# A change to a kernel

A Trainium2 kernel in Tile. Each change is traced through the code before it is run; then its result is given, and at the end why.

## The inputs

From the reference program:

~~~python
kernel_name = 'mk_cond_seq_d2_seqx_r2_6e005e'
~~~

The reference program's inputs, by name, type and shape:

~~~text
x: float32 [2, 2048, 512]
cond_1024: float32 [2, 512]
mask_BxSxSx11_ik0: int32 [2, 2048, 2048, 11]
L0_cond_Wq: float32 [512, 512]
L0_cond_bq: float32 [512]
L0_cond_Wk: float32 [512, 512]
L0_cond_bk: float32 [512]
L0_cond_Wv: float32 [512, 512]
L0_cond_bv: float32 [512]
L0_cond_Wo: float32 [512, 512]
L0_cond_bo: float32 [512]
L0_cond_Wln1: float32 [512, 1024]
L0_cond_bln1: float32 [1024]
L0_cond_Wln2: float32 [512, 1024]
L0_cond_bln2: float32 [1024]
L0_cond_W1: float32 [512, 2048]
L0_cond_b1: float32 [2048]
L0_cond_W2: float32 [2048, 512]
L0_cond_b2: float32 [512]
L1_cond_W_self: float32 [512, 1024]
L1_cond_b_self: float32 [512]
L1_cond_w_bias: float32 [11]
L1_cond_b_bias: float32 []
L1_cond_Wq: float32 [2, 512, 512]
L1_cond_bq: float32 [2, 512]
L1_cond_Wk: float32 [2, 512, 512]
L1_cond_bk: float32 [2, 512]
L1_cond_Wout: float32 [2, 16, 32, 512]
L1_cond_bout: float32 [2, 512]
~~~

## The kernel

This version passes the check below. Parts that the changes do not touch are left out, as marked.

~~~python
import math
from collections import deque
from contextlib import ExitStack, contextmanager
import concourse.bass as bass
import concourse.tile as tile
from concourse import mybir
from concourse.bass import ds, ts
from concourse.masks import make_identity
from concourse._compat import with_exitstack
F32 = mybir.dt.float32
F32R = mybir.dt.float32r
F16 = mybir.dt.float16
# ... lines 13 to 18 left out
DRAM = bass.MemoryType.DRAM
P = 128
B, S, D = 2, 2048, 512
KC = D // P
H, HD = 16, 32
# ... lines 24 to 26 left out
NT = S // P
TB = 512
NTB = S // TB
NU = NTB * NT // 2
VC = 1 + 2 * HD
M = 20
# ... lines 33 to 36 left out
SCALE = 1.0 / math.sqrt(HD)
TOP = 14 * math.log(2.0) / SCALE
EPS = 1e-5
# ... lines 40 to 45 stand in the diff
    __slots__ = ("index", "engine", "calls", "kind", "cost", "after", "deps", "left", "next",
                 "start", "wait", "port", "behind", "last")
def region(ap, home):
# ... lines 49 to 80 left out
        self.before = last.all if last is not None else ()
class Order:
    LATENCY = {"PE": dict(PE=0, ACT=230, DVE=290, POOL=270, SP=100),
# ... lines 84 to 90 left out
        self.data = 0.0
# ... lines 92 to 95 left out
    def add(self, engine, call, name, args, kw):
# ... lines 97 to 111 left out
        c, op.after = cost(engine, name, outs[0], ins, kw)
# ... lines 113 to 115 left out
        def wait(other, read=False):
            if other is op:
                return
            if other.engine == engine and not other.after:
                late = self.LATENCY[engine][engine] if read else 0
            else:
                late = self.LATENCY[other.engine][engine] + other.after
# ... lines 123 to 150 left out
    def together(self, engine):
        op = self.bundle = Op()
        op.engine, op.calls, op.cost, op.deps, op.start = engine, [], 0, {}, None
        op.port, op.behind, op.last = False, None, None
        op.index = len(self.ops)
        self.ops.append(op)
        yield
        self.bundle = None
    def flush(self):
# ... lines 160 to 162 left out
        def ready(op):
            t = max((d.start + late + (d.wait if late else 0) for d, late in op.deps.items()),
                    default=0.0)
            heapq.heappush(pend[op.engine], (t, op.index, op))
        def port(op):
            if not op.port:
                return 0.0
            late = op.engine == "POOL" and self.owner is not None and self.owner.engine == "DVE"
# ... lines 171 to 184 left out
        while len(done) < len(self.ops):
# ... lines 186 to 216 left out
            if op.after:
                late = 0.0 if e == "SP" else 690.0
# ... lines 219 to 244 left out
SWITCH = {"PE": 90.0, "ACT": 1283.0}
def kind(engine, name, args, ins):
    if engine == "PE":
        wide = ins[0].dtype not in (F16, BF16)
        return F32 if wide else SHORT if math.prod(c for _, c in args[0].ap[1:]) < 128 else HALF
# ... lines 250 to 264 left out
def cost(engine, name, out, ins, kw):
# ... lines 266 to 271 left out
        after = total / row * (9 + row / 24.5) / 16
        return (470.0, DONE + after) if engine == "SP" else (1040.0, DONE + 690.0 + after)
    pointers = sum(math.prod(c for _, c in a.ap[1:]) == 1 for a in ins) if n > 1 else 0
    n_in = max([n] + [math.prod(c for _, c in a.ap[1:]) for a in ins])
    psum = any(getattr(a.tensor, "space", None) == PSUM for a in ins)
# ... lines 277 to 282 stand in the diff
    if engine == "POOL":
        return (36 + 0.83 * n, 0.0) if not ins else (161 + 0.833 * n, 0.0) \
            if name == "tensor_scalar" else (146 + (1.89 if out.dtype != F32R else 2.1) * n, 0.0)
    fast = name in ("tensor_copy", "tensor_scalar", "memset") and not psum
    return 66 + (0.525 if fast else 1.05) * n_in + 60 * min(pointers, 2), 0.0
class Engine:
    def __init__(self, order, name, engine):
        self.order, self.name, self.engine = order, name, engine
    def __getattr__(self, name):
        call = getattr(self.engine, name)
        if not self.order.on:
            return call
        return lambda *args, **kw: self.order.add(self.name, call, name, args, kw)
class Slots:
    def __init__(self, order, pool, plan):
        self.order, self.pool, self.plan, self.turn = order, pool, plan, {}
    def __call__(self, tag, shape, dtype, name):
# ... lines 300 to 303 left out
        self.order.home[t.tensor.name] = slot
        return t
def places():
    w = lambda *ranges: [f"w{i}" for a, b in ranges for i in range(a, b)]
    h = lambda *ranges: [f"h{i}" for a, b in ranges for i in range(a, b)]
    el = [f"el{i}" for i in range(4)]
    q = [f"q{i}" for i in range(3)]
# ... lines 311 to 340 stand in the diff
    return plan
@with_exitstack
def transformer_then_graph_attention(
# ... lines 344 to 346 left out
):
    nc = tc.nc
    const = ctx.enter_context(tc.tile_pool(name="const", bufs=1))
    dram = ctx.enter_context(tc.tile_pool(name="dram", bufs=1, space=DRAM))
    sb_pool = ctx.enter_context(tc.tile_pool(name="slots", bufs=1))
    ps_pool = ctx.enter_context(tc.tile_pool(name="banks", bufs=1, space=PSUM))
    ident = const.tile([P, P], F32, name="ident", tag="ident")
    make_identity(nc, ident)
    order = Order(tc)
    T, V, A, G, Q = (Engine(order, n, e) for n, e in (
        ("PE", nc.tensor), ("DVE", nc.vector), ("ACT", nc.scalar), ("POOL", nc.gpsimd),
# ... lines 358 to 364 stand in the diff
        return const.tile(shape, dtype, name=name, tag=name)
    def load(t, src):
        Q.dma_start(out=t, in_=src)
        return t
    def copy(eng, dst, src):
        if eng is A:
            A.copy(dst, src)
        elif eng is G:
            G.tensor_scalar(dst, src, 1.0, 0.0, ALU.mult, ALU.add)
        else:
            V.tensor_copy(dst, src)
    def split(hi, lo, src, eh, el):
        copy(eh, hi, src)
        el.tensor_tensor(lo, src, hi if hi.dtype == F16 else hi.bitcast(F32), ALU.subtract)
    def mm3(acc, lh, ll, rh, rl, start, stop):
        T.matmul(acc, lhsT=lh, rhs=rh, start=start, stop=False)
        T.matmul(acc, lhsT=lh, rhs=rl, start=False, stop=False)
        T.matmul(acc, lhsT=ll, rhs=rh, start=False, stop=stop)
    kpf = lambda w: w.rearrange("(k p) f -> p k f", p=P)
    eps = fixed([P, 1], "eps")
    G.memset(eps, EPS)
# ... lines 386 to 397 stand in the diff
    x1_dram = [dram.tile([TB, D], F32, name=f"x1_{i}", tag=f"x1_{i}") for i in range(B * NTB)]
    x2_dram = [dram.tile([TB, D], F32, name=f"x2_{i}", tag=f"x2_{i}") for i in range(B * NTB)]
    lab_dram = [dram.tile([P, 4 * M], F32, name=f"lab_{i}", tag=f"lab_{i}") for i in range(B * NT)]
    w_dram = [[dram.tile([P, 2 * KC * P], F32, name=f"w_{n}_{g}", tag=f"w_{n}_{g}")
               for g in range(NG)] for n in range(2)]
    vmul_dram = dram.tile([1, D], F32, name="vmul_row", tag="vmul_row")
    cond_dram = dram.tile([B, D], F32, name="cond_row", tag="cond_row")
    row_dram = [dram.tile([P, 32], F16, name=f"row_{n}", tag=f"row_{n}") for n in range(4)]
# ... lines 406 to 409 left out
    order.on = True
    cond_t = load(fixed([P, KC, B], "cond_t"), condT)
    bln = [load(fixed([P, 2 * KC], f"bln{i}"), bc) for i, bc in enumerate((bln1C, bln2C))]
    bqk = fixed([P, 2, KC], "bqk")
# ... lines 414 to 442 left out
    def up():
        n_up[0] += 1
        return bank("up", [P, TB], F32, f"up_{n_up[0]}")
    def late():
        n_up[0] += 1
        return bank("late", [P, TB], F32, f"late_{n_up[0]}")
    def misc():
# ... lines 450 to 508 left out
        Q.dma_start(out=w_dram[n][g], in_=t.bitcast(F32).rearrange("p v k c -> p (v k c)"))
    w_first = [split_weights(n, 0, "wg_a") for n in range(2)]
    w_v, vmul = [], []
    def value_weights():
# ... lines 513 to 520 left out
        A.activation(bnd, bound, AF.Sqrt, scale=1024.0)
# ... lines 522 to 530 left out
        Q.dma_start(out=vmul_dram, in_=mag[0:1])
        vmul.append(load(fixed([P, KC], "vmul"), vmul_dram.rearrange("o (g p) -> p (o g)", p=P)))
        V.tensor_scalar(bnd, part[:, 1].bitcast(F32), 2.0 ** 13, None, ALU.mult)
        V.tensor_tensor(bv_b, bv_b, bnd, ALU.mult)
        for v in range(2):
            w_v.append([sb("wv", [P, 2, D], F32R, f"wv_{v}_{i}") for i in range(2)])
        for k in range(KC):
            V.tensor_tensor(w_vr[:, k], w_vr[:, k], bnd, ALU.mult)
            split(w_v[0][k // 2][:, k % 2], w_v[1][k // 2][:, k % 2], w_vr[:, k], A, G)
# ... lines 540 to 547 left out
    def statistics(src, n, name, mv=None, rs=None):
        mv = sb("mv", [P, n, 2], F32, f"mv_{name}") if mv is None else mv
        rs = sb("rstd", [P, n], F32, f"rs_{name}") if rs is None else rs
        for i in range(n):
            st = sb("bn", [P, 6], F32, f"st_{name}_{i}")
            V.bn_stats(st, src(i))
            V.bn_aggr(mv[:, i, :], st)
            yield mv, rs
        A.activation(rs, mv[:, :, 1], AF.Sqrt, bias=eps)
# ... lines 557 to 563 stand in the diff
        else:
            mv, rs = stats
        for t in range(4):
            r = xt[t // 2][:, t % 2, :]
            V.tensor_scalar(r, r, mv[:, t, 0:1], rs[:, t:t + 1], ALU.subtract, ALU.mult)
            if t % 2:
                yield
        for c in range(KC):
            pt = ps()
            for t in range(4):
                T.transpose(pt[:, ts(t, P)], xt[t // 2][:, t % 2, ts(c, P)], ident)
            A.activation(pt, pt, AF.Identity, bias=mods[:, ln, KC + c, b:b + 1],
                         scale=mods[:, ln, c, b:b + 1])
            split(hi(c), lo(c), pt, A, V)
            yield HOLD if c == 0 else None
# ... lines 579 to 583 left out
        return [[sb(f"h{v}{p}", [P, TB], F32R, f"h{v}_{b}_{tb}_{c}{name}") for c in range(KC)]
                for v in "hl"]
    def first_norm(b, tb, ps, xt, fast, to, stats=None):
# ... lines 587 to 593 stand in the diff
            else:
                for c in range(KC):
                    Q.dma_start(out=h_dram[b][tb][v, c], in_=to[b, tb][v][c].bitcast(F32))
    def reload(b, tb, to, name):
        to[b, tb] = features(b, tb, 0, name)
        for c in range(KC):
            for v in range(2):
                Q.dma_start(out=to[b, tb][v][c].bitcast(F32), in_=h_dram[b][tb][v, c])
    def project(b, tb, ps, hi, lo, fast, groups=range(NG), values=True):
# ... lines 603 to 606 left out
        def product(operands):
            while side and not fast:
                aside()
                yield None
            pp = ps()
            for k in range(KC):
                lh, ll, rh, rl = operands(k)
                for v, (a, c) in enumerate(((lh, rh), (lh, rl), (ll, rh))):
                    T.matmul(pp, lhsT=a, rhs=c, start=(k == 0 and v == 0),
                             stop=(k == KC - 1 and v == 2))
                    if fast and (3 * k + v) % 2:
                        aside()
                        yield pp
                if not fast:
                    yield pp
        def scaled(w, g, pp):
            A.activation(pp, pp, AF.Identity, bias=bqk[:, w, g:g + 1], scale=qk_scale[:, w, g:g + 1])
        def finish_q(g, pp, dst):
            scaled(0, g, pp)
            o2 = sb("qk2", [P, 2, TB], F16, f"q2_{b}_{tb}_{g}")
            def one():
                split(o2[:, 0, :], o2[:, 1, :], pp, A, V)
                Q.dma_start(out=dst, in_=o2)
            side.append(one)
        def finish_k(g, pp, dst):
            scaled(1, g, pp)
            o2 = sb("qk2", [P, 2, TB], F16, f"k2_{b}_{tb}_{g}")
            k1 = sb("uf", [P, TB // 2], F32, f"uf_{b}_{tb}_{g}")
            u2 = sb("u2", [P, 2, TB // 2], F16, f"u2_{b}_{tb}_{g}")
            first, second = pp[:, 0:TB // 2], pp[:, TB // 2:TB]
            def one():
                A.copy(k1, first)
                split(o2[:, 0, :], o2[:, 1, :], pp, A, V)
                Q.dma_start(out=dst, in_=o2)
            def two():
                V.tensor_tensor(second, second, k1, ALU.subtract)
            def three():
                split(u2[:, 0], u2[:, 1], second, A, V)
                Q.dma_start(out=ud_dram[b][:, ts(g, P), ts(tb, TB // 2)]
                            .rearrange("v p t -> p v t"), in_=u2)
            side.extend((one, two, three))
        for g in groups:
            for w in range(2):
                if fast:
                    wg = w_first[w]
                else:
                    wg = sb("wg", [P, 2, KC, P], F32R, f"wg_{b}_{tb}_{g}_{w}")
                    Q.dma_start(out=wg.bitcast(F32).rearrange("p v k c -> p (v k c)"),
                                in_=w_dram[w][g])
                wgh, wgl = ([wg[:, v, k, :] for k in range(KC)] for v in range(2))
                for pp in product(lambda k: (wgh[k], wgl[k], hi[k], lo[k])):
                    yield
                dst = qk_dram[b][w][:, ts(g, P), ts(tb, TB)].rearrange("v p t -> p v t")
                (finish_k if w else finish_q)(g, pp, dst)
                yield
# ... lines 662 to 667 stand in the diff
            def low():
                V.tensor_tensor(vs[:, :, 1 + HD:VC], v3, vs[:, :, 1:1 + HD], ALU.subtract)
                Q.dma_start(out=v_dram[b][tb * TB + t * P:tb * TB + (t + 1) * P, :],
                            in_=vs.rearrange("p h c -> p (h c)"))
            side.extend((high, low))
        for t in range(4 if values else 0):
            for pp in product(lambda k: (hi[k][:, ts(t, P)], lo[k][:, ts(t, P)],
# ... lines 675 to 677 left out
            V.tensor_tensor(pp, pp, bv_b, ALU.add)
            finish_v(t, pp)
# ... lines 680 to 683 left out
    KS = 3 * HD + 2
# ... lines 685 to 687 left out
    def stacks(i):
# ... lines 689 to 691 left out
        if i == 0:
            ust.append(sb("w14", [3 * HD, 2, 2, TB], F16, "ust"))
        ones = sb("ones", [2, TB], F16, f"ones_{i}")
        G.memset(ones, ONE)
        for j in range(2):
            for a in range(2):
                Q.dma_start(out=kst[i][3 * HD:KS, j, a], in_=ones)
    top_c = fixed([P, 1], "top_c")
    G.memset(top_c, TOP / ONE)
# ... lines 701 to 712 stand in the diff
    def load_queries(n, j):
        b, h = heads[n]
        put(qst[n % 2][:, j].rearrange("p a t -> p (a t)"),
            qk_dram[b][0][:, ts(h, HD), ts(j, 2 * TB)], 2)
    def load_keys(n, j):
        b, h = heads[n]
        put(kst[n % 3][:, j].rearrange("p a t -> p (a t)"),
            qk_dram[b][1][:, ts(h, HD), ts(j, 2 * TB)], 1)
    def load_differences(n, j, both=False):
        b, h = heads[n]
        t = slice(j * TB, (j + 1 + both) * TB)
        put(ust[0][:, n % 2].rearrange("p j t -> p (j t)")[:, t], ud_dram[b][:, ts(h, HD), t], 1)
    def load_values(b, g):
        va[b, g] = [sb("va" if i < 2 else "va_rest", [P, min(VT, NT - VT * i), 4 * VC], F16,
                       f"va_{b}_{g}_{i}") for i in range(-(-NT // VT))]
        for i, t in enumerate(va[b, g]):
# ... lines 729 to 734 stand in the diff
        n, t, half = piece(m)
        mxs[m, c] = bank(f"mx{c}", [P, TB], F32, f"mx{c}_{m}")
        T.matmul(mxs[m, c], lhsT=qst[n % 2][0:3 * HD, t // 8, t % 8 // 4, ts(t % 4, P)],
                 rhs=ust[0][:, n % 2, half] if c else kst[n % 3][0:3 * HD, half, :, 0:TB // 2],
                 start=True, stop=True)
    def magnitude(m):
        ab = sb("ab", [P, TB], F32, f"ab_{m}")
        A.activation(ab, mxs.pop((m, 1)), AF.Relu)
        mxs[m] = ab
    def largest(m):
# ... lines 745 to 748 left out
        V.tensor_tensor_reduce(out=sums, in0=mxs.pop((m, 0)), in1=mxs.pop(m), scale=1.0,
                               scalar=-3.4e38, op0=ALU.add, op1=ALU.max,
                               accum_out=m2s[n][:, t, half:half + 1])
    def largest_rows(n, j):
# ... lines 753 to 756 left out
        A.activation(m3, m1, AF.Identity, bias=top_c, scale=-1.0 / ONE)
        A.copy(hl[:, 0:8], m3)
        G.tensor_tensor(hl[:, 8:16], m3, hl[:, 0:8], ALU.subtract)
# ... lines 760 to 762 left out
        Q.dma_start(out=rd, in_=tr)
        Q.dma_start(out=qst[n % 2][3 * HD:KS, j].rearrange("v i t -> v (i t)")
                    .rearrange("v (j a c) -> v j a c", a=4, c=32),
                    in_=rd.rearrange("(a v j) c -> v j a c", a=4, v=4)[0:2])
    def scores(i):
        n, qb, kt = i // (2 * NU), i // 2 % NU // 8, i % 16
        sts[i] = bank("st", [P, TB], F32, f"st_{i}")
        T.matmul(sts[i], lhsT=kst[n % 3][:, kt // 8, kt % 8 // 4, ts(kt % 4, P)],
                 rhs=qst[n % 2][:, qb // 2, qb % 2], start=True, stop=True)
    def shares(u):
        return SHARES[0 if u < (H - 2) * NU else 1 if u < N - NU else 2]
    def exponents(i):
        u = i // 2
# ... lines 776 to 788 stand in the diff
        g, hh = h // 4, h % 4
        eh, el = ehs[u // EQ % 3][:, u % EQ], els.pop(u)
# ... lines 791 to 796 stand in the diff
                v = va[b, g][kt // VT][:, kt % VT, hh * VC:(hh + 1) * VC]
                for q in range(4):
                    qs = slice(a * TB + q * P, a * TB + (q + 1) * P)
                    T.matmul(av[:, q, 0:VC], lhsT=eh[:, qs], rhs=v,
# ... lines 801 to 809 stand in the diff
        rec = av[:, :, VC]
        V.reciprocal(rec, av[:, :, 0])
        V.tensor_tensor(o, o, rec.unsqueeze(2).to_broadcast([P, 4, HD]), ALU.mult)
        Q.dma_start(
            out=o_dram[b][g][ts(qb, TB), ts(hh, HD)].rearrange("(t p) f -> p t f", p=P), in_=o)
    def loads(u):
        n, i = u // NU, u % NU
        if n + 2 < len(heads):
# ... lines 818 to 823 left out
        if n % 4 == 3 and n + 1 < len(heads) and i == 1:
            b, h = heads[n + 1]
# ... lines 826 to 836 left out
                pass
    def attend(n, work=None):
        for u in range(n * NU, (n + 1) * NU):
# ... lines 840 to 847 stand in the diff
                    pair_scores(m + 1, 1)
                    pair_scores(m + 1, 0)
# ... lines 850 to 858 stand in the diff
            loads(u)
            if work is not None:
                order.gate = gates.get(u - 2)
                work.step()
                order.gate = None
    wo = {}
    def output_weights():
        for g in range(NG):
            t = wo[g] = sb("wo", [P, 2, D], F32R, f"wo_{g}")
            r = load(sb("xr", [P, D], F32, f"wo_raw_{g}"), Wo[ts(g, P), :])
            G.tensor_scalar(r, r, vmul[0][:, g:g + 1], None, ALU.mult)
            yield
            split(t[:, 0], t[:, 1], r, A, V)
            yield
    def output(ps, b, groups, bo_b, tail=""):
        ng = len(groups)
        def loaded(t):
            i, r = b * NTB + t // 4, ts(t % 4, P)
            ob = sb("ob" + tail, [P, ng, P], F32, f"ob_{b}_{groups[0]}_{t}")
            for k, g in enumerate(groups):
                Q.dma_start(out=ob[:, k, :], in_=o_dram[b][g][ts(t, P), :])
            xr = sb("xr", [P, D], F32, f"xr_{b}_{groups[0]}_{t}")
            Q.dma_start(out=xr, in_=x[b, ts(t, P), :] if 0 in groups else x1_dram[i][r, :])
            return ob, xr
        new = loaded(0)
        yield
        for t in range(NT):
            i, r = b * NTB + t // 4, ts(t % 4, P)
            ob, xr = new
            pt = ps()
            for k in range(ng):
                T.transpose(pt[:, ts(k, P)], ob[:, k, :], ident)
# ... lines 891 to 893 left out
            o2 = sb("oo2" + tail, [P, 2, ng, P], F32R, f"oo2_{b}_{groups[0]}_{t}")
            A.copy(o2[:, 0], pv)
            V.tensor_tensor(o2[:, 1], pv, o2[:, 0].bitcast(F32), ALU.subtract)
            if t + 1 < NT:
                new = loaded(t + 1)
            yield
            pp = ps()
            for k in range(ng):
                w = wo[groups[k]]
                mm3(pp, o2[:, 0, k, :], o2[:, 1, k, :], w[:, 0], w[:, 1], k == 0, k == ng - 1)
                if k < ng - 1:
                    yield
            V.tensor_tensor(xr, pp, xr, ALU.add)
            Q.dma_start(out=x1_dram[i][r, :], in_=xr)
            yield
    def later_setup(ps):
        for oc in range(2 * KC):
            w = load(sb("ob", [P, KC, P], F32, f"wln2_{oc}"), kpf(Wln2)[:, :, ts(oc, P)])
            yield
            yield from modulation(1, oc, lambda k: w[:, k, :], ps())
        bself_c = load(fixed([P, KC], "bself_c"), bselfC)
        for b in range(B):
            G.tensor_copy(qb_c[:, b, :, 1], bself_c)
        for fc in range(KC):
            w = load(sb("ob", [P, KC, P], F32, f"wsq_{fc}"), kpf(WselfT[D:2 * D])[:, :, ts(fc, P)])
            yield
            pq = ps()
            for k in range(KC):
                T.matmul(pq[:, 0:B], lhsT=w[:, k, :], rhs=cond_t[:, k, :], start=(k == 0),
# ... lines 923 to 925 left out
        for b in range(B):
            pr = ps()
            for fc in range(KC):
                T.matmul(pr[0:2, ts(fc, P)], lhsT=qb_c[:, b, fc, :], rhs=ident, start=True,
                         stop=True)
            row = sb("xr", [1, D], F32, f"cond_row_{b}")
            V.tensor_copy(row, pr[0:1, :])
# ... lines 933 to 939 stand in the diff
        yield
        hi, lo = h2[i] = [], []
        def new(to, name):
# ... lines 943 to 949 stand in the diff
        pair_scores(m, 1)
        pair_scores(m, 0)
# ... lines 952 to 957 left out
        for i, _ in enumerate(work):
# ... lines 959 to 964 left out
    def norm(tb):
        xt = x_first[tb] if tb < 2 else load_x(0, tb, "x_a")
        return first_norm(0, tb, up, xt, True, h1)
    def some(tb, groups, values, ps=up):
        return project(0, tb, ps, *h1[0, tb], True, groups, values)
# ... lines 970 to 972 left out
    for _ in range(7):
# ... lines 974 to 992 left out
    for j in range(2):
        for m in range(NT // 2 if j == 0 else NT, NT + j * NT):
            first_largest(m)
# ... lines 996 to 1006 stand in the diff
        pair_scores(NU, 1 - c)
    def rest_of(b, groups):
        for tb in range(NTB):
            reload(b, tb, h1, f"_{groups[0]}")
            yield
            yield from project(b, tb, misc, *h1.pop((b, tb)), False, groups, False)
    mv1, rs1 = fixed([P, NT, 2], "mv_all"), fixed([P, NT], "rs_all")
    def second_statistics():
        for tb in range(NTB):
            xt = load_x(1, tb, "x")
            yield
            for i in range(4):
                st = sb("bn", [P, 6], F32, f"st_b_{tb}_{i}")
                V.bn_stats(st, xt[i // 2][:, i % 2, :])
                V.bn_aggr(mv1[:, tb * 4 + i, :], st)
                yield
    def second_batch():
        A.activation(rs1, mv1[:, :, 1], AF.Sqrt, bias=eps)
        V.reciprocal(rs1, rs1)
        for tb in range(NTB):
            xt = load_x(1, tb, "x")
            yield
            yield from first_norm(1, tb, misc, xt, False, h1,
                                  (mv1[:, tb * 4:tb * 4 + 4], rs1[:, tb * 4:tb * 4 + 4]))
            yield from project(1, tb, misc, *h1.pop((1, tb)), False)
    def to_half():
        yield from rest_of(0, (1,))
        others = second_statistics()
        for i, _ in enumerate(rest_of(0, (2, 3))):
# ... lines 1036 to 1038 left out
        for _ in others:
            pass
        yield from second_batch()
    def from_half():
        yield from later_setup(misc)
# ... lines 1044 to 1050 stand in the diff
            if n:
                work.rest()
            work = Background(works[n]())
# ... lines 1054 to 1061 stand in the diff
    def ps_h():
        n_up[0] += 1
        return bank("ph", [P, TB], F32, f"ph_{n_up[0]}")
    po = [bank(n, [P, TB], F32, f"po_{n}") for n in ("s0", "s1", "s2", "x0")]
# ... lines 1066 to 1068 left out
    def mlp_weights():
        n = 0
        for j in range(NFC // 2):
# ... lines 1072 to 1082 left out
            for to, w in ((w1h, w1[0]), (w1l, w1[1]), (w2h, w2[0]), (w2l, w2[1])):
                to.append(w)
            for a in range(2):
                k2 = slice(2 * a, 2 * a + 2)
                for h_, l_, src in (
# ... lines 1088 to 1090 left out
                    r = load(sb("wr", list(h_.shape), F32, f"wr_{n}"), src)
                    split(h_, l_, r, A, V if n % 2 else G)
                    n += 1
            yield
    def labels():
# ... lines 1096 to 1098 left out
        for b in range(B):
# ... lines 1100 to 1120 left out
            for t in range(NT):
# ... lines 1122 to 1125 left out
                cv = sb("cvt", [P, 2, 2, M], F32, f"cvt_{i}")
# ... lines 1127 to 1130 left out
                oo = sb("oo", [P, 2, 2, M], F32, f"oo_{i}")
# ... lines 1132 to 1136 left out
    NCH = 2 * HM // P
# ... lines 1138 to 1145 left out
    def folded():
# ... lines 1147 to 1153 left out
        def spill(dst, shape, src, eh, el):
            n_f[0] += 1
            both = sb("fs", [shape[0], 2, *shape[1:]], F32R, f"fs_{n_f[0]}")
            for v in range(2):
                t = both[:, v]
                if v == 0:
                    hi = t
                    copy(eh, t, src)
                else:
                    el.tensor_tensor(t, src, hi.bitcast(F32), ALU.subtract)
                Q.dma_start(out=dst(v), in_=t.bitcast(F32))
        gbq = load(fixed([P, 2, KC], "gbq"), gbqC)
        gy = fixed([P, 2, KC, B, 2], "gy")
        for d in range(2):
            for c in range(KC):
                w = fw(kpf(gWqT[d])[:, :, ts(c, P)])
                pk = misc()
                for fc in range(KC):
                    n_f[0] += 1
                    r = load(sb("ws", [P, D], F32, f"ws_{n_f[0]}"), WselfN[ts(fc, P), :])
                    T.matmul(pk, lhsT=w[:, fc, :], rhs=r, start=(fc == 0), stop=(fc == KC - 1))
                t = sb("ft", [P, D], F32, f"ft_{d}_{c}")
                A.copy(t, pk)
                Q.dma_start(out=gt_dram[d][c], in_=t)
                yield
                pk = misc()
                for fc in range(KC):
                    T.matmul(pk[:, 0:2 * B], lhsT=w[:, fc, :], rhs=qb_c[:, :, fc, :],
                             start=(fc == 0), stop=(fc == KC - 1))
# ... lines 1183 to 1188 stand in the diff
        for b in range(B):
            V.tensor_scalar(gate[:, b:b + 1], gsum[:, b * NT:b * NT + 1], 0.0, None, ALU.not_equal)
            pt = misc()
            T.matmul(pt[0:1, 0:P], lhsT=gate[:, b:b + 1], rhs=ident, start=True, stop=True)
            V.tensor_copy(g40[0:1, b, :], pt[0:1, 0:M])
            x2t = fw(x2_dram[b * NTB][0:P, :])
            px = misc()
            for c in range(KC):
                T.transpose(px[:, ts(c, P)], x2t[:, ts(c, P)], ident)
            V.tensor_copy(x40[:, :, b, :], px.rearrange("p (c t) -> p c t", c=KC)[:, :, 0:M])
            yield
        gbk = load(fixed([P, 2, KC], "gbk"), gbkC)
        km = load(fixed([P, 4], "km"), kmask)
        rows = [sb("fv", [2, D], F32, f"rows_{b}") for b in range(B)]
# ... lines 1203 to 1209 stand in the diff
            pk = misc()
            for k in range(KC):
                T.matmul(pk[:, 0:B * M], lhsT=w[:, k, :],
                                 rhs=x40[:, k].rearrange("p b m -> p (b m)"),
                                 start=(k == 0), stop=False)
            for b in range(B):
                T.matmul(pk[:, b * M:(b + 1) * M], lhsT=rows[b][:, ts(fc, P)],
                                 rhs=g40[:, b, :], start=False, stop=(b == B - 1))
            V.tensor_copy(kv[:, fc].rearrange("p b m -> p (b m)"), pk[:, 0:B * M])
            yield
        for d in range(2):
            kbd = [sb("kbd", [P, B, 4, M], F32, f"kbd_{d}_{c}") for c in range(KC)]
            for c in range(KC):
                w = fw(kpf(gWkT[d])[:, :, ts(c, P)])
                pk = misc()
                for k in range(KC):
                    T.matmul(pk[:, 0:B * M], lhsT=w[:, k, :],
                                     rhs=kv[:, k].rearrange("p b m -> p (b m)"),
                                     start=(k == 0), stop=(k == KC - 1))
                kh = sb("kh", [P, B, M], F32, f"kh_{d}_{c}")
                V.tensor_scalar(kh.rearrange("p b m -> p (b m)"), pk[:, 0:B * M],
                                gbk[:, d, c:c + 1], SCALE, ALU.add, ALU.mult)
                for b in range(B):
                    V.tensor_tensor(kbd[c][:, b], kh[:, b, :].unsqueeze(1).to_broadcast([P, 4, M]),
                                    km.unsqueeze(2).to_broadcast([P, 4, M]), ALU.mult)
                yield
            for k in range(KC):
                w = fw(gt_dram[d].rearrange("c p f -> p c f")[:, :, ts(k, P)])
                for half in range(2):
                    pk = misc()
                    for c in range(2):
                        T.matmul(pk[:, ts(c, B * NR)], lhsT=w[:, 2 * half + c, :],
                                 rhs=kbd[2 * half + c].rearrange("p b h m -> p (b h m)"),
# ... lines 1243 to 1274 left out
    def graph_weights():
        gm = load(fixed([P, NCH, HC], "gm"), gmask)
        for b in range(B):
            for c in range(NQ):
# ... lines 1279 to 1287 left out
                for v in range(2):
                    u = slice(c * NB, min((c + 1) * NB, 2 * KC))
                    Q.dma_start(out=t[v][:, 0:u.stop - u.start].bitcast(F32),
                                      in_=gq_dram[b][v][:, u, :])
                    gq[b][v].append(t[v])
                yield
            if b == 0:
                for c in range(2):
                    for v in range(2):
                        t = weight([P, 2, D], f"wx_{v}_{c}")
                        Q.dma_start(out=t.bitcast(F32), in_=wx_dram[v][:, ts(c, 2), :])
                        wx.append(t)
                    yield
            if b == 0:
                t = [weight([P, NCH, HC, HD], f"gv_{v}") for v in range(2)]
            else:
                t = sb("w8", [P, 2, NCH, HC, HD], F32R, "gv_1")
                t = [t[:, v] for v in range(2)]
            for v in range(2):
                gc = load(sb("gc", [P, NCH, HD], F32, f"gc_{b}_{v}"),
                          gv_dram[b][v].rearrange("h d m f -> (h d m) f")
                          .rearrange("(c p) f -> p c f", p=P))
                V.tensor_tensor(t[v], gc.unsqueeze(2).to_broadcast([P, NCH, HC, HD]),
                                gm.unsqueeze(3).to_broadcast([P, NCH, HC, HD]), ALU.mult)
                gv[b].append(t[v])
            yield
    b2_b = load(sb("b2", [P, D], F32, "b2_b"), b2.partition_broadcast(P))
    out_work = output(misc, 1, (NG - 1,), None, "_b")
# ... lines 1316 to 1318 left out
    next(w_work)
    fold_work, graph_work = folded(), graph_weights()
    last_exp = gates[N - 1]
# ... lines 1322 to 1328 stand in the diff
            g2 = gs.pop(fc)
            for t in range(4):
                mm3(po[t], g2[0][:, ts(t, P)], g2[1][:, ts(t, P)], w2h[fc // 2][:, fc % 2, :],
                    w2l[fc // 2][:, fc % 2, :], fc == 0, fc == NFC - 1)
        def residual(t):
            rt = load(sb("res", [P, D], F32, f"res_{i}_{t}"), x1_dram[i][ts(t, P), :])
            G.tensor_tensor(rt, rt, b2_b, ALU.add)
            return rt
        for fc in range(NFC):
# ... lines 1338 to 1341 left out
            for k in range(KC):
                mm3(ph, w1h[fc // 2][:, k, f], w1l[fc // 2][:, k, f], hi[k], lo[k],
                    k == 0, k == KC - 1)
            if fc == NFC - 1 and nxt is not None:
                for _ in nxt:
# ... lines 1347 to 1349 left out
            gf = sb("gf", [P, TB], F32, f"gf_{i}_{fc}")
            order.gate = last_exp
            last_gelu = A.activation(gf, ph, AF.Gelu, bias=b1_c[:, fc:fc + 1])
            order.gate = None
            g2 = gs[fc] = g2_t[:, fc % 2, 0], g2_t[:, fc % 2, 1]
            split(g2[0], g2[1], gf, V, V)
            if nxt is not None and held is None:
                held = next(nxt, None)
# ... lines 1358 to 1402 left out
        Q.dma_start(out=rows[0:1, b, :], in_=cond_dram[b:b + 1])
        Q.dma_start(out=rows[1:4, b, :], in_=brows)
# ... lines 1405 to 1410 left out
    def graph_load(i):
        b, t = i // NT, i % NT
        x2t = load(sb("x2t", [P, D], F32, f"x2_{i}"), x2_dram[i // 4][ts(i % 4, P), :])
        oo = sb("oos", [P, 2, 2, M], F32, f"oo2_{i}")
        Q.dma_start(out=oo.rearrange("p o d m -> p (o d m)"), in_=lab_dram[i])
# ... lines 1416 to 1441 left out
        order.gate = last_gelu
        A.activation(wf, wf, AF.Exp)
        order.gate = None
# ... lines 1445 to 1449 left out
    def graph_outputs(i, x2t, xh, xl, ga, w):
# ... lines 1451 to 1459 left out
        pp = bank("gp", [P, TB], F32, f"gp_{i}")
# ... lines 1461 to 1463 left out
        T.matmul(pp, lhsT=ga, rhs=rwr[:, b, :], start=False, stop=False)
# ... lines 1465 to 1470 left out
        Q.dma_start(out=out[b, ts(t, P), :], in_=o)
# ... lines 1472 to 1523 left out
~~~

## The check

Each version is built for the chip and then run in the instruction-level simulator with its race detector on. The run must end, and the outputs must be finite and agree with the reference within bounds. A version can fail by a data race, a semaphore race, a deadlock, NaN or inf, wrong values, a read of memory that it has not written, or a refusal by the build. The simulator fills memory that was never written with NaN and refuses most reads of bytes that still belong to an earlier tile. Tile gives a tile its slot at its first write; tiles of one tag take their slots in the order in which the code first writes them, while other ready work may be reordered; a deadlock over slots is found when the kernel is built. The race detector takes semaphore waits and drains, with what follows from them, as order. Queue order serves between TensorE's matmuls and transposes, except in the row-tile case below; on another engine it does not order a compute instruction's write after an earlier compute instruction's read, whatever the distance. It also counts as data races, when nothing orders them, two engines on one PSUM bank and 32-partition quadrant, reads included; two matmuls from different row tiles of one tiling mode into one bank and quadrant; and two Pool instructions in which different Q7 cores both read or both write the same 16 partitions, the cores being counted from each operand's start partition. A wait on an engine's compute instruction covers its earlier compute instructions. Most reads of SBUF or PSUM bytes last written under another tensor's name are refused, padding included.

## Change 1, to the kernel above

~~~diff
--- before.py
+++ after.py
@@ -40,6 +40,8 @@
 SHARES = 512, 528, 820
 LOW, WEIGH = 9, 11
 EQ = 4
+KX = 7
+XLAG = 3
 PACES = {0: 0.9, 1: 1.25, 2: 1.25, 17: 0.8, 18: 0.42, 28: 0.55}
 NEG = 9000000000000000.0
 class Op:
@@ -277,6 +279,8 @@
     if engine == "PE":
         wide = ins[0].dtype == F32
         passes = 1 if not wide else 2 if name == "transpose" else 4
+        if wide and n == TB // 2:
+            passes = 2.2
         return max(25.0, n * 0.4167 * passes + 2.7), 0.0
     if engine == "ACT":
         return (52 if psum else 93) + 0.8325 * n + 93 * min(pointers, 1), 0.0
@@ -311,30 +315,29 @@
     plan = {
         "raw": q, "wv": [f"v{i}" for i in range(4)], "wg_a": w((5, 7)),
         "wg_b": ["w1"], "x_a": w((7, 9), (2, 4)), "vs_a": ["w4", "eh2", "w0"],
-        "hf_a": ["el0", "el1"], "kf_a": ["h8", "el3"], "hh0": h((0, 4)), "hl0": h((4, 8)),
+        "hh0": h((0, 4)), "hl0": h((4, 8)),
         "hh1": ["eh0"], "hl1": ["eh1"], "ones": ["el2"],
         "squares": ["l0"], "g_c": ["l1"], "g_b": ["l2"], "w2": ["vf0", "ab0", "el0", "el1"],
         "bnd": ["h9"], "mag": ["el3"], "part": ["eh2"], "mod_row": ["w9"],
         "va": w((2, 4), (0, 2)), "va_rest": ["l2", "l3"], "el": el,
         "ab": ["ab0", "ab1"], "sums": ["l0"], "os": ["l4", "l5"],
         "vs": w((4, 5)), "bv": ["vf1"], "bo": w((6, 7)), "qk2": w((15, 17)), "u2": ["h9"],
-        "wg": w((5, 7)), "x": w((7, 9)), "kf": ["h8"], "uf": ["l1"], "vf": ["vf0"], "qf": ["vf0"],
-        "hf": ["vf0"],
+        "wg": w((5, 7)), "x": w((7, 9)), "uf": ["l1"], "vx": ["h8"], "xo": ["xo"],
         "m2": ["m2_0", "m2_1"], "m1": ["m1_0", "m1_1"], "tr": ["tr_0", "tr_1"],
         "m3": ["m3_0", "m3_1"], "mv": ["mv_0", "mv_1"], "rstd": ["rstd_0", "rstd_1"],
         "bn": ["bn_0", "bn_1"],
         "wo": [f"v{i}" for i in range(4)], "xr": ["vf0", "vf1"], "ob": ["h8", "h9"],
-        "oo2": w((15, 17)), "x1_a": w((7, 9)), "ob_b": ["l9"], "oo2_b": ["v2"],
+        "oo2": w((15, 17)), "x1_a": w((7, 9)), "ob_b": ["l0"], "oo2_b": ["v2"],
         "w": w((4, 6), (7, 9), (2, 4), (14, 15), (11, 13), (9, 10), (15, 17), (10, 11), (13, 14),
                (0, 2)),
         "w8": ["eh0", "eh1"], "w16": q, "gh": h((0, 4), (8, 9)), "gl": h((4, 8), (9, 10)),
-        "x1": ["v0", "v1"], "hf_m": ["v3"], "wr": ["ab0", "ab1"] + el[2:4], "gf": el[0:2],
+        "x1": ["v0", "v1"], "wr": ["ab0", "ab1"] + el[2:4], "gf": el[0:2],
         "g2": ["eh2"], "b2": w((6, 7)), "res": el[2:4] + ["ab0", "ab1"],
         "wbl": ["l0"], "ai": ["l1", "vf0", "vf1"], "af": ["l2"], "cv": ["l3"], "lab1": ["l4", "l5", "l6", "l7"],
-        "cvt": ["l8"], "oo": ["l9"],
+        "cvt": ["v3"], "oo": ["v2"],
         "fw": ["vf0", "vf1"], "fv": ["ab0", "ab1"], "fs": ["v2"], "fq": ["l0", "l1", "l2", "l3"],
         "ws": ["ab0", "ab1"] + el[2:4], "ft": ["v2"],
-        "kbd": ["l4", "l5", "l6", "l7"], "gc": ["l4", "l5", "l6", "l7"], "kv": ["l8"], "kh": ["m1_0", "m1_1"],
+        "kbd": ["l4", "l5", "l6", "l7"], "gc": ["l4", "l5", "l6", "l7"], "kv": ["v3"], "kh": ["m1_0", "m1_1"],
         "x2t": ["vf0", "vf1", "ab0", "ab1"], "oos": ["l0", "l1", "l2", "l3"], "sc": ["v0", "v1", "v2"],
         "rwr": ["v3"], "gar": ["h2"], "gmx": ["mv_0", "mv_1"], "gsm": ["tr_0", "tr_1"], "o": el[2:4],
     }
@@ -358,7 +361,7 @@
         ("SP", nc.sync)))
     sb = Slots(order, sb_pool, places())
     bank = Slots(order, ps_pool, {
-        "up": ["s0", "s1", "s2", "av", "misc"], "late": ["av", "misc"], "st": ["s0", "s1", "s2"], "mx0": ["x0", "x1"],
+        "up": ["s0", "s1", "s2", "av", "misc"], "late": ["av", "misc"], "st": ["s0", "s1"], "ot": ["s2"], "mx0": ["x0", "x1"],
         "mx1": ["x2"], "ph": ["x1", "x2", "av"], "gs": ["misc", "s0", "s1"], "gp": ["s2", "x0"],
         "pg": ["x1", "x2", "av"]})
     def fixed(shape, name, dtype=F32):
@@ -386,12 +389,12 @@
     mods = fixed([P, 2, 2 * KC, B], "mods")
     qb_c = fixed([P, B, KC, 2], "qb_c")
     gsum = fixed([P, B * NT], "gsum")
-    x40 = fixed([P, KC, B, M], "x40")
     qk_dram = [[dram.tile([2, D, S], F16, name=f"qk_{b}_{w}", tag=f"qk_{b}_{w}")
                 for w in range(2)] for b in range(B)]
     ud_dram = [dram.tile([2, D, S // 2], F16, name=f"ud_{b}", tag=f"ud_{b}") for b in range(B)]
     h_dram = [[dram.tile([2, KC, P, TB], F32, name=f"h_{b}_{tb}", tag=f"h_{b}_{tb}")
                for tb in range(NTB)] for b in range(1)]
+    vx_dram = [dram.tile([2 * P, D], F32, name=f"vx_{b}", tag=f"vx_{b}") for b in range(B)]
     v_dram = [dram.tile([S, H * VC], F16, name=f"v_{b}", tag=f"v_{b}") for b in range(B)]
     o_dram = [[dram.tile([S, P], F32, name=f"o_{b}_{g}", tag=f"o_{b}_{g}")
                for g in range(NG)] for b in range(B)]
@@ -557,7 +560,7 @@
         V.reciprocal(rs, rs)
         yield mv, rs
     HOLD = "hold"
-    def norm_block(ps, xt, ln, b, name, hi, lo, tag, stats=None, lows=(V, G)):
+    def norm_block(ps, xt, ln, b, name, hi, lo, stats=None):
         if stats is None:
             for mv, rs in statistics(lambda t: xt[t // 2][:, t % 2, :], 4, name):
                 yield
@@ -587,7 +590,7 @@
         to[b, tb] = features(b, tb, tb % 2 if fast else 0, "")
         hi, lo = to[b, tb]
         yield from norm_block(ps, xt, 0, b, f"a{b}_{tb}", lambda c: hi[c], lambda c: lo[c],
-                              "hf_a" if fast else "hf", stats)
+                              stats)
         for v in range(2 if b == 0 else 0):
             if fast and tb % 2:
                 Q.dma_start(out=h_dram[b][tb][v].rearrange("c p t -> p c t"), in_=whole[v].bitcast(F32))
@@ -662,6 +665,10 @@
         def finish_v(t, pp):
             vs = sb("vs_a" if fast else "vs", [P, H, VC], F16, f"vs_{b}_{tb}_{t}")
             v3 = pp.rearrange("p (h d) -> p h d", d=HD)
+            if (tb * TB // P + t) // 2 == KX:
+                vx = sb("vx", [P, D], F32, f"vx_{b}_{t}")
+                A.copy(vx, pp)
+                Q.dma_start(out=vx_dram[b][t % 2 * P:(t % 2 + 1) * P], in_=vx)
             def high():
                 copy(A, vs[:, :, 1:1 + HD], v3)
                 G.memset(vs[:, :, 0:1], 1.0)
@@ -701,12 +708,20 @@
     hl_p = [fixed([P, 32], f"hl_{i}", F16) for i in range(2)]
     for i in range(2):
         G.memset(hl_p[i], 0.0)
+    xas = [fixed([P, 2, 4, 1 + HD], f"xa_{i}") for i in range(2)]
+    for i in range(2):
+        G.memset(xas[i], 1.0)
+    XR = P // 2 + 1 + HD
+    pick = fixed([XR, 1 + HD], "pick")
+    G.memset(pick, 0.0)
+    for r in (0, P // 2):
+        G.tensor_copy(pick[r:r + 1 + HD], ident[0:1 + HD, 0:1 + HD])
     heads = [(b, h) for b in range(B) for h in range(H)]
     N = len(heads) * NU
     gates = {}
     pe = {}
     va, m2s, sts, avs, mxs = {}, {}, {}, {}, {}
-    es, ehs, els = [], [], {}
+    es, ehs, els, xos = [], [], {}, {}
     def put(dst, src, low):
         for v, part in enumerate((0, 1, 0) if low == 1 else (0, 0, 1)):
             Q.dma_start(out=dst[v * HD:(v + 1) * HD], in_=src[part])
@@ -729,6 +744,9 @@
             r = slice(VT * i * P, min(VT * i + VT, NT) * P)
             Q.dma_start(out=t, in_=v_dram[b][r, g * 4 * VC:(g + 1) * 4 * VC]
                         .rearrange("(t p) c -> p t c", p=P))
+        for a in range(2):
+            Q.dma_start(out=xas[g % 2][:, a, :, 1:1 + HD],
+                        in_=vx_dram[b][ts(a, P), ts(g, P)].rearrange("p (h d) -> p h d", d=HD))
     def piece(m):
         return (0, *first[m]) if m < NU else (m // NU, m % NU // 2, m % 2)
     def pair_scores(m, c):
@@ -776,13 +794,26 @@
         gates[u] = A.activation(es[u // EQ % 3][:, u % EQ, ts(i % 2, TB)], sts.pop(i), AF.Exp,
                                 scale=SCALE)
     def high_parts(i):
-        G.dma_start(out=ehs[i % 3], in_=es[i % 3])
+        n = EQ - (i * EQ % 8 + EQ > KX)
+        G.dma_start(out=ehs[i % 3][:, 0:n], in_=es[i % 3][:, 0:n])
     def low_parts(u):
         e, eh = es[u // EQ % 3][:, u % EQ], ehs[u // EQ % 3][:, u % EQ]
         el = els[u] = sb("el", [P, 2 * TB], F16, f"el_{u}")
         cd = shares(u)
         G.tensor_tensor(el[:, cd:], e[:, cd:], eh[:, cd:], ALU.subtract)
         V.tensor_tensor(el[:, 0:cd], e[:, 0:cd], eh[:, 0:cd], ALU.subtract)
+    def weigh_whole(u):
+        n, qb = u // NU, u % NU // 8
+        b, h = heads[n]
+        ot = bank("ot", [P, TB], F32, f"ot_{n}_{qb}")
+        for i in range(2):
+            for a in range(2):
+                T.matmul(ot[a * P // 2:a * P // 2 + 1 + HD, ts(i, TB // 2)],
+                         lhsT=xas[h // 4 % 2][:, a, h % 4],
+                         rhs=es[u // EQ % 3][:, u % EQ, a * TB + i * TB // 2:][:, 0:TB // 2],
+                         start=True, stop=True)
+        xo = xos[n, qb] = sb("xo", [XR, TB], F32, f"xo_{n}_{qb}")
+        A.copy(xo, ot[0:XR])
     def weigh(u):
         n, qb, kp = u // NU, u % NU // 8, u % 8
         b, h = heads[n]
@@ -791,6 +822,12 @@
         if kp == 0:
             avs[0] = bank("av", [P, 4, VC + 1], F32, f"av_{n}_{qb}")
         av = avs[0]
+        if kp == KX - 1:
+            xo = xos.pop((n, qb))
+            with order.together("PE"):
+                for q in range(4):
+                    T.matmul(av[:, q, 0:1 + HD], lhsT=xo[:, ts(q, P)], rhs=pick, start=False,
+                             stop=False, skip_group_check=True)
         with order.together("PE"):
             for a in range(2):
                 kt = 2 * kp + a
@@ -801,9 +838,9 @@
                              start=(kp == 0 and a == 0 and q == 0), stop=False,
                              skip_group_check=True)
                     T.matmul(av[:, q, 0:1 + HD], lhsT=el[:, qs], rhs=v[:, 0:1 + HD],
-                             start=False, stop=(kp == 7 and a == 1 and q == 3),
+                             start=False, stop=(kp == KX - 1 and a == 1 and q == 3),
                              skip_group_check=True)
-        if kp < 7:
+        if kp < KX - 1:
             return
         o = sb("os", [P, 4, HD], F32, f"os_{n}_{qb}")
         V.tensor_reduce(o, av[:, :, 1:VC].rearrange("p q (v d) -> p q d v", v=2), AX.X, ALU.add)
@@ -840,8 +877,8 @@
             i, m = u % NU, u + NU
             for a in range(2):
                 exponents(2 * u + a)
-                if 2 * u + a + 3 < 2 * N:
-                    scores(2 * u + a + 3)
+                if 2 * u + a + 2 < 2 * N:
+                    scores(2 * u + a + 2)
             if m < N:
                 magnitude(m)
                 if m + 1 < N:
@@ -850,9 +887,11 @@
                 largest(m)
             if u % EQ == 0 and u:
                 high_parts(u // EQ - 1)
-            if u >= LOW:
+            if u >= LOW and (u - LOW) % 8 != KX:
                 low_parts(u - LOW)
-            if u >= WEIGH:
+            if u >= XLAG and (u - XLAG) % 8 == KX:
+                weigh_whole(u - XLAG)
+            if u >= WEIGH and (u - WEIGH) % 8 != KX:
                 weigh(u - WEIGH)
             if m < N and i in (NU // 2 - 1, NU - 1):
                 largest_rows(n + 1, i // (NU // 2))
@@ -933,7 +972,7 @@
             Q.dma_start(out=cond_dram[b:b + 1], in_=row)
             yield
     h2 = {}
-    def second_norm(ps, i, xtag, tag):
+    def second_norm(ps, i, xtag):
         xt = [load(sb(xtag, [P, 2, D], F32, f"x1_{i}_{j}"),
                    x1_dram[i][j * TB // 2:(j + 1) * TB // 2].rearrange("(t p) f -> p t f", p=P))
               for j in range(2)]
@@ -943,7 +982,7 @@
             to.append(sb(name, [P, TB], F32R, f"{name}_{i}_{len(to)}"))
             return to[-1]
         yield from norm_block(ps, xt, 1, i // NTB, f"m{i}", lambda c: new(hi, "gh"),
-                              lambda c: new(lo, "gl"), tag, lows=(V, V))
+                              lambda c: new(lo, "gl"))
     h1 = {}
     first = [(t, a) for t0 in (0, NT // 2) for a in range(2) for t in range(t0, t0 + NT // 2)]
     def first_largest(m):
@@ -996,11 +1035,13 @@
         largest_rows(0, j)
     for i in range(3):
         es.append(sb(f"q{i}", [P, EQ, 2 * TB], F32, f"e_{i}"))
-    for i in range(3):
+    for i in range(2):
         scores(i)
     beside(some(2, (), True, late), (), 1)
     beside(some(3, (), True, late), (), 1)
     load_values(0, 0)
+    zero = bank("ot", [P, TB], F32, "ot_zero")
+    V.memset(zero, 0.0)
     for i in range(3):
         ehs.append(sb(f"eh{i}", [P, EQ, 2 * TB], F16, f"eh_{i}"))
     for c in range(2):
@@ -1044,7 +1085,7 @@
         yield from output_weights()
         bo_b = from_half.bo_b = load(sb("bo", [P, D], F32, "bo_b"), bo.partition_broadcast(P))
         yield from output(misc, 0, range(NG), bo_b)
-        yield from second_norm(misc, 0, "x1_a", "hf")
+        yield from second_norm(misc, 0, "x1_a")
     works = {0: to_half, 17: from_half, 28: lambda: output(misc, 1, range(NG - 1), from_half.bo_b)}
     for n in range(len(heads)):
         if n in works:
@@ -1054,8 +1095,9 @@
         work.pace = PACES.get(n, work.pace)
         attend(n, work)
     high_parts(N // EQ - 1)
-    for u in range(N - WEIGH, N):
-        if u + WEIGH - LOW < N:
+    weigh_whole(N - 1)
+    for u in range(N - WEIGH, N - 1):
+        if u + WEIGH - LOW < N - 1:
             low_parts(u + WEIGH - LOW)
         weigh(u)
     work.rest()
@@ -1183,6 +1225,8 @@
                 V.tensor_copy(gy[:, d, c], pk[:, 0:2 * B].rearrange("p (b r) -> p b r", b=B))
                 V.tensor_scalar(gy[:, d, c, :, 1], gy[:, d, c, :, 1], gbq[:, d, c:c + 1], None,
                                 ALU.add)
+        kvx = sb("kv", [P, 2, KC, B, M], F32, "kvx")
+        kv, x40 = kvx[:, 0], kvx[:, 1]
         g40 = fixed([2, B, M], "g40")
         G.memset(g40, 1.0)
         gate = fixed([P, B], "gate40")
@@ -1203,7 +1247,6 @@
         for b in range(B):
             Q.dma_start(out=rows[b][0:1], in_=cond_dram[b:b + 1])
             Q.dma_start(out=rows[b][1:2], in_=brows[0:1])
-        kv = sb("kv", [P, KC, B, M], F32, "kv")
         for fc in range(KC):
             w = fw(kpf(WselfT[0:D])[:, :, ts(fc, P)])
             spill(lambda v: wx_dram[v][:, :, ts(fc, P)], [P, KC, P], w, V, G)
@@ -1322,7 +1365,7 @@
     g2_t = sb("g2", [P, 2, 2, TB], F32R, "g2")
     for i in range(B * NTB):
         hi, lo = h2.pop(i)
-        nxt = second_norm(misc, i + 1, "x1", "hf_m") if i + 1 < B * NTB else None
+        nxt = second_norm(misc, i + 1, "x1") if i + 1 < B * NTB else None
         held = None
         gs = {}
         def mlp_out(fc):
~~~

### Trace

1. The diff, hunk by hunk.
- Constants: adds `KX = 7`, `XLAG = 3`.
- `cost`: a PE estimate for wide matmuls of 256 columns; it affects ordering only.
- `places`: drops unused tags, adds "vx" on `h8` and "xo" on its own slot, moves "ob_b" to `l0`, "cvt" and "kv" to `v3`, "oo" to `v2`.
- Banks: "st" shrinks to `s0`, `s1`; the new "ot" takes `s2`.
- `x40` leaves the fixed pool; `vx_dram[b]`, [256, 512] F32, is added.
- `norm_block` loses `tag` and `lows`, `second_norm` loses `tag`, and the callers drop these arguments.
- `finish_v`: copies `pp` to `vx` and stores it for two token tiles.
- New fixed tiles `xas` [128, 2, 4, 33] and `pick` [97, 33].
- `load_values`: loads `xas[g % 2]` from `vx_dram`.
- `high_parts`: casts fewer units.
- `weigh_whole`: four F32 matmuls into `ot`, copied to `xo`.
- `weigh`: folds `xo` into `av` at kp = 6 and finishes there.
- `attend`: score lead 3 becomes 2; unit 7 of each 8 goes to `weigh_whole`.
- Prologue: two scores, a zeroing of `ot_zero`.
- Epilogue: `weigh_whole(N - 1)`, loops end at N - 2.
- `folded`: `kv` and `x40` share `kvx`.

2. Score banks. With two slots, `scores(2u+a+2)` takes the slot just read by `exponents(2u+a)`. The prologue issues `scores(0)`, `scores(1)` on `s0`, `s1`. The last is i = 2N-1, from u = N-1, a = -1+... checked directly: at u = N-2, a = 1 gives 2N-1; at u = N-1 the guard `< 2 * N` fails. Every index is produced once, so the lead is consistent.

3. Signatures. The printed body of `norm_block` uses neither `tag` nor `lows`, and all printed callers are updated. Closed.

4. `vx` and `xas`. `(tb * 4 + t) // 2 == 7` holds for tb = 3, t = 2, 3, key tiles 14 and 15, stored at rows `t % 2 * P`. Unit kp = 7 covers kt = 14, 15, which match a = 0, 1. Batch 0: `some(3, (), True, late)` precedes `load_values(0, 0)`. `xas[g % 2]` column 0 stays 1.0 from the memset and columns 1:33 hold head `h % 4` of group g. Is `xas[g % 2]` overwritten early? `load_values` for head n+1 is issued at i == 1 of head n with `n % 4 == 3`; it fills the other parity. The last use of that parity, head n-4's `weigh_whole`, lies far behind. For batch 1, `second_batch` belongs to `to_half`; its end relative to head 15 rests on pace lines left out, and `v_dram[1]` has the same need. The slot `h8` for "vx" is shared with "ob" and "gh", used from head 17 on, after `work.rest()`.

5. `high_parts`. EQ = 4; `i * 4 % 8 + 4` is 4 for even i and 8 for odd i, so n = 4 or 3. Unit 7 is not cast, and `low_parts` and `weigh` skip it by `% 8 != KX`. In the epilogue u runs N-11 to N-2 with N = 1024; N-11 = 1013 has kp 5, and u = 1015 = N-9 has kp 7.

6. Epilogue, unit 1015. The loop reads `weigh(u)` with no `KX` test. Main loop: `weigh(u - 11)` last ran for 1012; `low_parts(u - 9)` last for 1014. The epilogue calls `low_parts(u + 2)`: at u = 1013 that is `low_parts(1015)`. It reads `ehs[1015 // 4 % 3][:, 3]` = `ehs[253 % 3 = 1][:, 3]`. `high_parts(253)` has odd i and wrote only [0:3]. The tile `eh_1` is one tile for all trips, and even i with i % 3 == 1 (4, 10, ..., 250) wrote position 3. So those bytes hold stale but written data of unit 1003 under the same name; no refusal there. `es[1][:, 3]` still holds unit 1015, since group 256 does not exist.

7. Then `weigh(1015)`: n = 31, qb = `1015 % 32 // 8` = 2, kp = 7. `weigh(1014)` has already finished the block: reduced into `o`, written `rec` into `av[:, :, VC]`, stored to `o_dram`. `weigh(1015)` takes `av = avs[0]`, the same tile, pops `els[1015]` which exists, and accumulates with `start=False`: kt = 14, 15 of `va`, still loaded in full. The high product uses the stale `eh` from unit 1003, and the low product uses `el = e - eh_stale` in F16. `kp < KX - 1` is false, so a new `o` named `os_31_2` is formed and stored over the same `o_dram` rows. Keys 14 and 15 are counted twice, once through `xo` and once here, with an extra stale term on the low value columns. Numerator and denominator both double-count two tiles of sixteen, so 512 rows of head 15 in batch 1 change at the percent level. The values stay finite: exponentials are capped near 2^14 by `TOP`, within F16. Whether a repeated tile name or a matmul after `stop` is refused lies in `Slots` lines left out and in `skip_group_check=True`, which the call passes. This fault is certain if the run gets that far.

8. `weigh_whole` timing. Unit 8k+7 runs at u = 8k+10; `weigh(8k+6)` runs at u = 8k+17, so `xos.pop` finds it. The next `xo` comes at 8k+18, after the pop, so one slot serves. The `es` group is rewritten at 8k+16 or later. `weigh_whole(1023)` precedes `weigh(1022)` in the epilogue; 1015 ran at u = 1018.

9. `ot` accumulation. Outputs start at partition 0 and 64, 33 rows, quadrants 0-1 and 2-3, columns 256 each, all `start=True, stop=True`. The Trainium skill, "PSUM — Partial Sum Buffer", states that a first matmul clears bits, not data, so the i = 1 matmul leaves i = 0's result. These are column tiles with K = 128, not row tiles. Arithmetic holds.

10. `A.copy(xo, ot[0:XR])` reads partitions 0 to 96. The matmuls write partitions 0:33 and 64:97 of `ot_{n}_{qb}`. Who writes 33:64? Only `V.memset(zero, 0.0)`, on the tile `ot_zero`, a different name in slot `s2`. Each `bank("ot", ...)` call returns a new tile. So the first copy, from `ot_0_0` at u = 10, reads 31 partitions last written under `ot_zero`. The check refuses most reads of bytes last written under another tensor's name, padding included. No printed line writes these rows under the new name, and the zero rows of `pick` act only after the read.

11. `pick`. `G.tensor_copy(pick[64:97], ident[0:33])` runs on Pool with input from partition 0 and output from 64. Counted from each operand's start, the first copy has cores 0 to 2 read `ident` partitions 0 to 32 and the second the same cores, so the reads agree. The writes: the memset has core 4 on partitions 64 to 79, the second copy core 0. Both write the same bytes, so Tile tracks a write after write; whether that becomes a wait on one engine is not printed. The two copies write disjoint partitions. A race here is possible, not established.

12. Slot moves. `kvx` is 2·4·2·20·4 = 1280 bytes on `v3`, after "cvt" in `labels`; "oo", "fs", "ft", "oo2_b" share `v2` as short-lived tiles. Their interleaving sits in lines left out. Space: `xo` adds 2 KiB and `xas` about 2 KiB, while `l8`, `l9` and `x40` go; the total cannot be formed.

13. Ranking. The read in step 10 happens on every schedule, at the first query block, long before the epilogue double count of step 7. The Pool race of step 11 and slot trouble of step 12 are only possible. The forecast is a refused read of `ot` partitions 33 to 63.

Verdict before the run: it reads memory that it has not written, or goes out of bounds (chance of passing: 3 in 100).

### Result

The version read memory that it had not written, or went out of bounds.

~~~text
RuntimeError: Attempt to read data for psum tensor ot_0_0_578 (id: 162) accessed memory that's potentially conflicting with
  - ot_zero_488 (line 307, id: 113)
~~~

## Trying a fix

Step 10 found it: the copy `ot[0:XR]` reads `ot_0_0_578` at partitions 33 to 63, last written as `ot_zero_488` (its line 307, id 113). The repair needs zeroed rows under one name: one tile for all blocks. The epilogue's missing `KX` tests (steps 6, 7) are mended too.

~~~diff
--- before.py
+++ after.py
@@ -716,5 +716,5 @@
     G.memset(pick, 0.0)
     for r in (0, P // 2):
-        G.tensor_copy(pick[r:r + 1 + HD], ident[0:1 + HD, 0:1 + HD])
+        V.tensor_copy(pick[r:r + 1 + HD], ident[0:1 + HD, 0:1 + HD])
     heads = [(b, h) for b in range(B) for h in range(H)]
     N = len(heads) * NU
@@ -806,5 +806,5 @@
         n, qb = u // NU, u % NU // 8
         b, h = heads[n]
-        ot = bank("ot", [P, TB], F32, f"ot_{n}_{qb}")
+        ot = whole_ps
         for i in range(2):
             for a in range(2):
@@ -1041,6 +1041,6 @@
     beside(some(3, (), True, late), (), 1)
     load_values(0, 0)
-    zero = bank("ot", [P, TB], F32, "ot_zero")
-    V.memset(zero, 0.0)
+    whole_ps = bank("ot", [P, TB], F32, "ot_whole")
+    V.memset(whole_ps, 0.0)
     for i in range(3):
         ehs.append(sb(f"eh{i}", [P, EQ, 2 * TB], F16, f"eh_{i}"))
@@ -1096,9 +1096,11 @@
         attend(n, work)
     high_parts(N // EQ - 1)
-    weigh_whole(N - 1)
     for u in range(N - WEIGH, N - 1):
-        if u + WEIGH - LOW < N - 1:
+        if u + WEIGH - LOW < N - 1 and (u + WEIGH - LOW) % 8 != KX:
             low_parts(u + WEIGH - LOW)
-        weigh(u)
+        if u % 8 == KX:
+            weigh_whole(u + 8)
+        else:
+            weigh(u)
     work.rest()
     def ps_h():
~~~

The matmuls leave the zeroed rows alone, so every copy reads bytes of one tile. Unit 1015 is no longer weighed twice, and `weigh_whole(1023)` now follows `weigh(1014)`, which must first free the single `xo` slot. Vector copies into `pick` avoid differing Pool cores. No space is added. The main risk is the moved slots `v2`, `v3` and `l0`, whose users lie partly in left-out lines, and bounds on the values. Chance of passing: 66 in 100.

The patched version passed the check.

The pass confirms that one zeroed tile ends the refused read; the patched version was not run on a chip. For that read the patch only quiets the check: the slot, the memset and the bytes read are the same as before, now under one name. The epilogue hunks do change what the program computes. `ot` had one slot anyway, so reuse gives up no rotation. The epilogue's `KX` tests remove a second weighing of 1015, and `weigh_whole(1023)` gives up its earlier place. Neither these hunks nor the move of the `pick` copies to Vector is proven necessary.

## Why change 1 failed

The deciding rule is the check's own: most reads of bytes last written under another tensor's name are refused, padding included. Each `bank("ot", ...)` call made a new tile in slot `s2`, so a memset under one name could not serve a wider read under the next. Before the change there was no `ot` tile, and this copy with its gap did not exist.

Only the checker objects, as far as the printed lines go. The Trainium skill, "PSUM — Partial Sum Buffer", states that a first matmul clears bits but not data, and that inactive partitions of a written quadrant keep their data. No printed line writes partitions 33:64 of `s2` between the memset and these reads (not run on a chip).

The epilogue broke another rule, by the code: a unit must be weighed once. Before the change every unit went through `weigh`, so the loop needed no test of `KX`.

The trace in hindsight. Step 10 decided it, naming both tiles and partitions 33:64. Step 7's double count recounts (N = 1024, u from 1013 to 1022, 1015 % 8 = 7, stale unit 1003); the failing run stopped at the refused read and the patched version skips unit 1015. Its "percent level" was a guess.

Step 8's "The next `xo` comes at 8k+18, after the pop, so one slot serves" is false in the epilogue: `weigh_whole(N - 1)` was written before `weigh(1014)`, which pops the `xo` made at u = 1018. The single slot was thus asked for again before its holder was read. The patched version reverses the two.

Step 11 named a possible Pool race on `pick`; the copies moved to Vector. The pass does settle, for the check alone, step 12's slots and space and step 4's timing, which rested partly on left-out lines.

To carry over. When a change zeroes a PSUM slot once and later reads a partition range wider than the matmuls write, compare the written and read ranges and check that the memset and the read use the same tile object, not two allocations of one tag. When a loop gains a test that skips some units, check that its epilogue has the same test and the same order.
